# A change to a kernel

A Trainium2 kernel in raw Bass. Each change is traced through the code before it is run; then its result is given, and at the end why.

## The inputs

The reference program's inputs, by name, type and shape:

~~~text
x: float32 [5120, 64]
adj: float32 [5120, 5120]
L0_gnn_W_u: float32 [64, 64]
L0_gnn_diag_u: float32 [2048]
L0_gnn_par_u: float32 [2]
L0_gnn_W_i: float32 [64, 64]
L0_gnn_diag_i: float32 [3072]
L0_gnn_par_i: float32 [2]
L0_gnn_ln_gamma: float32 [64]
L0_gnn_ln_beta: float32 [64]
L1_gnn_W: float32 [64, 128]
~~~

## The kernel

This version passes the check below. Lines that stand in the diff are not repeated here, as marked.

~~~python
from contextlib import ExitStack
import concourse.bass as bass
from concourse import mybir
F32 = mybir.dt.float32
F32R = mybir.dt.float32r
BF16 = mybir.dt.bfloat16
ALU = mybir.AluOpType
ACT = mybir.ActivationFunctionType
AX = mybir.AxisListType
P = 128
N = 5120
D = 64
EPS = 1e-5
NT = N // P
BANK = 512
W = 256
CB = W // P
# ... lines 18 to 28 stand in the diff
RES = NB - 1
# ... lines 30 to 48 stand in the diff
        ident = sb("ident", [P, P])
        twoid = sb("twoid", [P, D])
# ... lines 51 to 65 stand in the diff
        st = sb("st", [P, 4, G, 6])
        mv = sb("mv", [P, 4, G, 2])
# ... lines 68 to 73 stand in the diff
        BACC, BFIN = 4, 6
        def bank(b, n=BANK):
            return ps[:, b * BANK:b * BANK + n]
        def tiles(b, n=G):
            return bank(b, n * D).rearrange("p (y d) -> p y d", d=D)
        yg = ps[:, YG * BANK:(YG + 2) * BANK].rearrange("p (y m d) -> p y m d", m=2, d=D)
        x_landed = [sem(f"x_landed{g}") for g in range(NG)]
# ... lines 81 to 95 stand in the diff
        hw_done = sem("hw_done")
        ef_ready = sem("ef_ready")
        eh_ready = sem("eh_ready")
        e_ready = sem("e_ready")
        xrb_ready = sem("xrb_ready")
        nat_h = sem("nat_h")
        nat_l = sem("nat_l")
        t_summed = sem("t_summed")
        t_copied = sem("t_copied")
        t_turned = sem("t_turned")
        t_high = sem("t_high")
        t_ready = sem("t_ready")
        h_summed = sem("h_summed")
# ... lines 109 to 115 stand in the diff
        hn_sd = sem("hn_sd")
        hn_ready = sem("hn_ready")
        x2_ready = sem("x2_ready")
        x2_var = sem("x2_var")
        x2_sd = sem("x2_sd")
        x2_rs = sem("x2_rs")
        f_ready = sem("f_ready")
        f_T = sem("f_T")
        fT_ready = sem("fT_ready")
# ... lines 125 to 134 stand in the diff
        final = sem("final")
        block = ctx.enter_context(nc.Block())
        def landed_a(i, g):
            return (i * (NU // SLOTS) + g // SLOTS + 1) * 16
# ... lines 139 to 176 stand in the diff
            nc.gpsimd.memset(twoid[:], 0.0).then_inc(pool_own, 1)
            nc.gpsimd.memset(zeros[:], 0.0).then_inc(consts, 1)
            nc.gpsimd.memset(eps[:], EPS).then_inc(consts, 1)
            pool.wait_ge(pool_own, 2)
            nc.gpsimd.affine_select(out=ident[:], in_=ident[:], compare_op=ALU.not_equal, fill=1.0, base=0,
                                    pattern=[[-1, P]], channel_multiplier=1).then_inc(consts, 1)
            nc.gpsimd.affine_select(out=twoid[:], in_=twoid[:], compare_op=ALU.not_equal, fill=1.0, base=0,
                                    pattern=[[-1, D]], channel_multiplier=1).then_inc(pool_own, 1)
# ... lines 185 to 213 stand in the diff
            pool.wait_ge(xrb_ready, NG)
# ... lines 215 to 233 stand in the diff
                    pe.wait_ge(h0T_ready, g)
                for y in range(G // 2):
                    mm = nc.tensor.transpose(bank(2)[:, y * P:(y + 1) * P], h0[:, g * G + 2 * y:g * G + 2 * y + 2, :],
                                             ident[:])
                mm.then_inc(h0_T, 1)
                pe.wait_ge(h0T_ready, g + 1)
                if g >= 1:
                    pe.wait_ge(ef_ready, g)
                who = 0 if g * G < UT else 1
                for y in range(G):
                    mm = nc.tensor.matmul(bank(3)[:, y * D:(y + 1) * D], fT[:, y // 2, :], wui[:, who, y % 2, :],
                                          start=True, stop=True)
                mm.then_inc(hw_done, 1)
            def sum_t(i, g):
                n = i * NU + g
                if g == 0 and not (isinstance(i, int) and i == 0):
                    pe.wait_ge(t_copied, i)
                for y in range(Y):
                    if y % 2 == 0:
                        pe.wait_ge(nat_l, n * 2 + y // 2 + 1)
                    a = (2 * g + y // 2) % 4
                    for s in range(2):
                        mm = nc.tensor.matmul(bank(TB, W), eg[:, g * Y + y, :, :], ring[:, a, s, (y % 2) * W:(y % 2 + 1) * W],
                                              start=(g == 0 and y == 0 and s == 0),
                                              stop=(g == NU - 1 and y == Y - 1 and s == 1), skip_group_check=True)
                mm.then_inc(t_summed, 1)
            def turn_t(i):
                pe.wait_ge(t_copied, i + 1)
                if not (isinstance(i, int) and i == 0):
                    pe.wait_ge(h_added, i * NS)
                for c in range(CB):
                    mm = nc.tensor.matmul(bank(ACC)[:, c * D:(c + 1) * D], tT[:, c * P:(c + 1) * P], twoid[:],
                                          start=True, stop=True)
                mm.then_inc(t_turned, 1)
            def sum_h(i, g):
                n = i * NU + g
                pe.wait_ge(piece_l, (n + 1) * CB)
                if g == 0:
                    pe.wait_ge(t_ready, i + 1)
                if g in IN_PSUM:
                    to = bank(IN_PSUM.index(g))
                else:
                    to = bank(ACC)
                    if IN_SBUF.index(g) > 0:
                        pe.wait_ge(h_added, i * NS + IN_SBUF.index(g))
                for c in range(CB):
                    for s in range(2):
                        mm = nc.tensor.matmul(to, th[:, c, :, :], kept[:, s, c, g * BANK:(g + 1) * BANK],
                                              start=(g in IN_SBUF and c == 0 and s == 0),
                                              stop=(g in IN_SBUF and c == CB - 1 and s == 1), skip_group_check=True)
                mm.then_inc(h_summed, 1)
            def turn_unit(i, g):
                n = i * NU + g
                for c in range(CB):
                    if not (isinstance(i, int) and n == 0):
# ... lines 289 to 295 stand in the diff
                    sum_t(i, g)
                    sum_h(i - 1, g)
                    turn_unit(i, g)
                turn_t(i)
            e_group(0)
            for g in range(NU):
                if g % 2 == 0:
                    pe.wait_ge(e_ready, g // 2 + 1)
                sum_t(0, g)
                turn_unit(0, g)
# ... lines 306 to 312 stand in the diff
            with pe.Fori(1, NB) as i:
                block_steps(i)
            def turn_h(c):
                units = range((c + 1) * G // Y)
                pe.wait_ge(h_copied, len([g for g in units if g in IN_PSUM]))
                pe.wait_ge(h_added, (NB - 1) * NS + len([g for g in units if g in IN_SBUF]))
                if c >= 2:
                    pe.wait_ge(hn_ready, c - 1)
                elif c == 1:
                    pe.wait_ge(piece_l, NB * NU * CB)
                for y in range(G):
                    k = c * G + y
                    mm = nc.tensor.matmul(bank(HB + c % 2)[:, y * D:(y + 1) * D], hT[:, k * P:(k + 1) * P], twoid[:],
                                          start=True, stop=True)
                mm.then_inc(h_turned, 1)
            def g_group(c):
                pe.wait_ge(f_ready, c + 1)
                if c >= 1:
                    pe.wait_ge(fT_ready, c)
                for y in range(G // 2):
                    mm = nc.tensor.transpose(bank(FB)[:, y * P:(y + 1) * P], fb[:, c % 2, 2 * y:2 * y + 2, :], ident[:])
                mm.then_inc(f_T, 1)
                pe.wait_ge(fT_ready, c + 1)
                if c >= 1:
                    pe.wait_ge(g_ready, c)
                else:
# ... lines 339 to 380 stand in the diff
                    pe.wait_ge(y_scaled, r)
                for y in range(Y):
                    mm = nc.tensor.matmul(bank(BFIN)[:, y * D:(y + 1) * D], yT[:, y * P:(y + 1) * P], twoid[:],
                                          start=True, stop=True)
                mm.then_inc(y_turned, 1)
            for g in range(Y):
                sum_h(NB - 1, g)
            for s in range(NG + LAG + 1):
                if s < NG:
                    turn_h(s)
                    for g in range(Y + 2 * s, min(Y + 2 * s + 2, NU)):
                        sum_h(NB - 1, g)
                if 0 <= s - LAG < NG:
                    g_group(s - LAG)
# ... lines 395 to 442 stand in the diff
                    act.wait_ge(hw_done, g)
                nc.scalar.copy(fT[:], bank(2).rearrange("p (y r) -> p y r", r=P)).then_inc(h0T_ready, 1)
            def e_high(g):
                act.wait_ge(ef_ready, g + 1)
                nc.scalar.copy(eg[:, g * G:(g + 1) * G, 0, :], fb[:, g % 2, :, :]).then_inc(eh_ready, 1)
            def high(i, g):
                act.wait_ge(landed[g % SLOTS], landed_a(i, g))
                if not (isinstance(i, int) and i == 0 and g < 2):
# ... lines 451 to 464 stand in the diff
                    act.wait_ge(t_turned, i)
                nc.scalar.copy(tT[:], bank(TB, W)).then_inc(t_copied, 1)
            def t_split(i):
                act.wait_ge(t_turned, i + 1)
                nc.scalar.copy(th[:, :, 0, :], tiles(ACC, CB)).then_inc(t_high, 1)
            def block_steps(i, more=True):
                for g in range(NU):
                    if g < NU - 2:
                        high(i, g + 2)
                    elif more:
                        high(i + 1, g + 2 - NU)
                    if g == NU - 1:
                        copy_t(i)
                    keep_high(i, g)
                t_split(i)
            h0_std(0)
            h0_relu(0)
            h0_std(1)
            h0T_copy(0)
            high(0, 0)
            e_high(0)
            h0_relu(1)
            high(0, 1)
            for g in range(NU):
                high(*((0, g + 2) if g < NU - 2 else (1, g + 2 - NU)))
                if g == NU - 1:
                    copy_t(0)
                keep_high(0, g)
                if g % 2 == 0 and g // 2 + 1 < NG:
                    h0T_copy(g // 2 + 1)
                    if g // 2 + 2 < NG:
                        h0_std(g // 2 + 2)
                        h0_relu(g // 2 + 2)
                    e_high(g // 2 + 1)
            t_split(0)
            with act.Fori(1, NB - 1) as i:
                block_steps(i)
            block_steps(NB - 1, more=False)
            for b, g in enumerate(IN_PSUM):
                act.wait_ge(h_summed, (NB - 1) * NU + g + 1)
                nc.scalar.copy(hT[:, g * BANK:(g + 1) * BANK], bank(b)).then_inc(h_copied, 1)
            def std(c, which, have, give):
# ... lines 507 to 520 stand in the diff
                    act.wait_ge(f_T, c + 1)
                    if c >= 1:
                        act.wait_ge(y_done, c)
                    nc.scalar.copy(fT[:], bank(FB).rearrange("p (y r) -> p y r", r=P)).then_inc(fT_ready, 1)
                if s < NG:
                    std(s, s % 2, hn_var, hn_sd)
                c = s - 2
                if 0 <= c < NG:
                    std(c, 2 + c % 2, x2_var, x2_sd)
                    act.wait_ge(x2_rs, c + 1)
                    if c >= 2:
                        act.wait_ge(f_T, c - 1)
                    for y in range(G):
                        a = nc.scalar.activation(fb[:, c % 2, y, :], xr[:, c * G + y, :], ACT.Relu,
                                                 bias=nm[:, c % 2, y:y + 1], scale=rs[:, 2 + c % 2, y:y + 1])
                    a.then_inc(f_ready, 1)
                c = s - LAG
                if 0 <= c < NG:
                    act.wait_ge(y_done, c + 1)
                    nc.scalar.copy(eg[:, c * G:(c + 1) * G, 0, :], yg[:, :, 1, :]).then_inc(gh_ready, 1)
                if s > LAG:
# ... lines 542 to 557 stand in the diff
                    if u == 1:
                        copy_y(r - 1)
                    if u == 12:
                        store(r - 1)
            copy_y(NU - 1)
            store(NU - 1)
            act.wait_ge(stored, 16 * NU)
        @block.vector
        def _(dve):
            own = [0]
            def link(ins):
# ... lines 569 to 576 stand in the diff
                link(ins)
                for y in range(G):
                    ins = nc.vector.bn_aggr(mv[:, which, y, :], st[:, which, y, :])
                ins.then_inc(give, 1)
            def reciprocal(which, have, c):
                dve.wait_ge(have, c + 1)
                link(nc.vector.reciprocal(rs[:, which, :], sd[:, which, :]))
            def neg_mean(slot, which, give):
                nc.vector.scalar_tensor_tensor(out=nm[:, slot, :], in0=mv[:, which, :, 0], scalar=-1.0,
# ... lines 586 to 597 stand in the diff
                dve.wait_ge(h0_ready, g + 1)
                e = fb[:, g % 2, :, :]
                link(nc.vector.tensor_tensor(e, tiles(3), coef[:, ks].unsqueeze(2).to_broadcast([P, G, D]), ALU.mult))
                nc.vector.tensor_tensor(e, e, h0[:, ks, :], ALU.add).then_inc(ef_ready, 1)
                dve.wait_ge(ef_ready, g + 1)
                dve.wait_ge(eh_ready, g + 1)
# ... lines 604 to 612 stand in the diff
                if g not in IN_SBUF:
# ... lines 614 to 620 stand in the diff
                                        ).then_inc(t_ready, 1)
            def block_steps(i):
                for g in range(NU):
                    add_h(i - 1, g)
                    keep_low(i, g)
# ... lines 626 to 661 stand in the diff
                if s < NG:
                    h = tiles(HB + s % 2)
                    dve.wait_ge(h_turned, s + 1)
                    moments(h, s % 2, hn_var)
                c = s - 2
                if 0 <= c < NG:
                    dve.wait_ge(x2_ready, c + 1)
                    moments(xr[:, c * G:(c + 1) * G, :], 2 + c % 2, x2_var)
# ... lines 670 to 676 stand in the diff
                    for g in range(Y + 2 * s, min(Y + 2 * s + 2, NU)):
                        add_h(NB - 1, g)
                if 0 <= c < NG:
                    reciprocal(2 + c % 2, x2_sd, c)
                    if c >= 2:
                        dve.wait_ge(f_ready, c - 1)
                    neg_mean(c % 2, 2 + c % 2, x2_rs)
                c = s - LAG
                if 0 <= c < NG:
                    dve.wait_ge(gh_ready, c + 1)
                    ks = slice(c * G, (c + 1) * G)
                    nc.vector.tensor_tensor(eg[:, ks, 1, :], yg[:, :, 1, :], eg[:, ks, 0, :].bitcast(F32), ALU.subtract)
                    nc.vector.tensor_tensor(xr[:, ks, :], yg[:, :, 0, :], xr[:, ks, :], ALU.add).then_inc(g_ready, 1)
                if s > LAG:
                    for u in range((s - LAG - 1) * 4, min((s - LAG) * 4, BU)):
                        b_low(0, u)
            link(nc.vector.tensor_reduce(rdeg[:, 0, :], degp[:], AX.X, ALU.add))
            link(nc.vector.tensor_scalar(rdeg[:, 1, :], rdeg[:, 0, :], 1.0, None, ALU.add))
            link(nc.vector.reciprocal(rdeg[:, 2, :], rdeg[:, 1, :]))
            def finish(r):
                dve.wait_ge(y_turned, r + 1)
                ks = slice(r * Y, (r + 1) * Y) if isinstance(r, int) else bass.ds(r * Y, Y)
                if not (isinstance(r, int) and r == 0):
                    dve.wait_ge(final, r)
                v = fb[:, 0, 0:Y, :]
                nc.vector.tensor_tensor(v, tiles(BFIN, Y), rdeg[:, 2, ks].unsqueeze(2).to_broadcast([P, Y, D]),
                                        ALU.mult).then_inc(y_scaled, 1)
                dve.wait_ge(y_scaled, r + 1)
                nc.vector.tensor_tensor(xr[:, ks, :], v, xr[:, ks, :], ALU.add).then_inc(final, 1)
            with dve.Fori(1, NU) as r:
                for u in range(BU):
                    b_low(r, u)
# ... lines 709 to 716 stand in the diff
    from concourse import mybir as _mybir
# ... lines 718 to 728 stand in the diff
~~~

## The check

Each version is built for the chip and then run in the instruction-level simulator with its race detector on. The run must end, and the outputs must be finite and agree with the reference within bounds. A version can fail by a data race, a semaphore race, a deadlock, NaN or inf, wrong values, a read of memory that it has not written, or a refusal by the build. The simulator fills memory that was never written with NaN and refuses most reads of bytes that still belong to an earlier tile.

## Change 1, to the kernel above

~~~diff
--- before.py
+++ after.py
@@ -18,11 +18,17 @@
 NB = N // W
 Y = BANK // P
 NU = NT // Y
-SLOTS = 5
+SLOTS = 10
 G = BANK // D
 NG = NT // G
 UT = 2048 // P
-SMALL = 14
+WUI = 0
+WBD = WUI + 4 * D
+DIAG = WBD + 4 * D
+PAR = DIAG + NT
+GAM = PAR + 4
+BET = GAM + D
+SMALL = BET + D
 IN_PSUM = [0, 2, 4, 6]
 IN_SBUF = [g for g in range(NU) if g not in IN_PSUM]
 NS = len(IN_SBUF)
@@ -30,19 +36,18 @@
 BU = NB - 1
 LAG = 3
 assert NU % SLOTS == 0 and NB % SLOTS == 0
-def build(nc, x, adj, W_u, diag_u, par_u, W_i, diag_i, par_i, gamma, beta, W1, out):
+def build(nc, x, units, units_T, small, out):
     with ExitStack() as ctx:
         def sb(name, shape, dt=F32):
             return ctx.enter_context(nc.sbuf_tensor(name, shape, dt))
         def sem(name):
             return ctx.enter_context(nc.semaphore(name))
         kept = sb("kept", [P, 2, CB, N], F32R)
-        nat = sb("nat", [P, SLOTS, Y, W])
+        nat = sb("nat", [P, SLOTS, Y * W])
         ring = sb("ring", [P, 4, 2, BANK], F32R)
         eg = sb("eg", [P, NT, 2, D], F32R)
         hT = sb("hT", [P, N])
         xr = sb("xr", [P, NT, D])
-        h0 = sb("h0", [P, NT, D])
         tT = sb("tT", [P, W])
         th = sb("th", [P, CB, 2, D], F32R)
         yT = sb("yT", [P, BANK])
@@ -51,15 +56,9 @@
         zeros = sb("zeros", [P, BANK], BF16)
         degp = sb("degp", [P, NT, NB])
         rdeg = sb("rdeg", [P, 3, NT])
-        dtab = sb("dtab", [NT, P])
         coef = sb("coef", [P, NT])
-        par = sb("par", [P, 2, 2])
         parp = sb("parp", [P, 2])
-        wui = sb("wui", [P, 2, 2, D])
-        wst = sb("wst", [P, 4, P])
-        wbd = sb("wbd", [P, 2, 2, D])
-        gam = sb("gam", [P, D])
-        bet = sb("bet", [P, D])
+        sm = sb("sm", [P, SMALL])
         eps = sb("eps", [P, 1])
         fb = sb("fb", [P, 2, G, D])
         fT = sb("fT", [P, G // 2, P])
@@ -68,6 +67,13 @@
         sd = sb("sd", [P, 4, G])
         rs = sb("rs", [P, 4, G])
         nm = sb("nm", [P, 2, G])
+        wui = sm[:, WUI:WBD].rearrange("p (w h d) -> p w h d", w=2, h=2)
+        wbd = sm[:, WBD:DIAG].rearrange("p (h m) -> p h m", h=2)
+        par = sm[:, PAR:GAM].rearrange("p (w n) -> p w n", w=2)
+        gam, bet = sm[:, GAM:BET], sm[:, BET:SMALL]
+        h0 = hT[:, 0:NT * D].rearrange("p (k d) -> p k d", d=D)
+        hn = hT[:].rearrange("p (c q) -> p c q", c=NG)[:, :, 0:G * D]
+        hn = hn.rearrange("p c (y d) -> p c y d", d=D)
         ps = ctx.enter_context(nc.psum_tensor("ps", [P, 8 * BANK], F32))
         ACC, TB, TR = 4, 5, 6
         YG, HB, FB = 2, 5, 7
@@ -81,15 +87,12 @@
         small_landed = sem("small_landed")
         landed = [sem(f"landed{s}") for s in range(SLOTS)]
         stored = sem("stored")
-        zeroed = sem("zeroed")
         consts = sem("consts")
-        tabs_T = sem("tabs_T")
-        tabs = sem("tabs")
         vec = sem("vec")
         pool_own = sem("pool_own")
         h0_var = sem("h0_var")
         h0_sd = sem("h0_sd")
-        h0_rs = sem("h0_rs")
+        h0_norm = sem("h0_norm")
         h0_ready = sem("h0_ready")
         h0_T = sem("h0_T")
         h0T_ready = sem("h0T_ready")
@@ -109,7 +112,7 @@
         h_added = sem("h_added")
         h_copied = sem("h_copied")
         piece_T = sem("piece_T")
-        piece_h = sem("piece_h")
+        piece_h = [sem(f"piece_h{c}") for c in range(CB)]
         piece_l = sem("piece_l")
         h_turned = sem("h_turned")
         hn_var = sem("hn_var")
@@ -125,10 +128,10 @@
         y_done = sem("y_done")
         gh_ready = sem("gh_ready")
         g_ready = sem("g_ready")
-        b_T = sem("b_T")
         b_h = sem("b_h")
         b_l = sem("b_l")
         b_used = sem("b_used")
+        y_summed = sem("y_summed")
         y_copied = sem("y_copied")
         y_turned = sem("y_turned")
         y_scaled = sem("y_scaled")
@@ -139,38 +142,45 @@
         def landed_b(r, u):
             per = NB // SLOTS - (u % SLOTS == SLOTS - 1)
             return (NB * NU // SLOTS + r * per + u // SLOTS + 1) * 16
-        def unit_source(rows, cols):
-            return adj[rows, cols].rearrange("(y p) c -> p y c", p=P)
+        def rows_of(dram, n):
+            return dram[n * P:(n + 1) * P, :] if isinstance(n, int) else dram[bass.ds(n * P, P), :]
         @block.sync
         def _(sp):
-            for g in range(NG):
-                sp.dma_start(xr[:, g * G:(g + 1) * G, :],
-                             x[g * G * P:(g + 1) * G * P, :].rearrange("(k p) d -> p k d", p=P)).then_inc(x_landed[g], 16)
-            def load_a(i, g, cols):
+            def load_x(g):
+                sp.dma_start(xr[:, g * G:(g + 1) * G, :], x[:, g * G:(g + 1) * G, :]).then_inc(x_landed[g], 16)
+            def load_a(i, g):
                 if not (isinstance(i, int) and i == 0 and g < SLOTS):
                     sp.wait_ge(piece_T, (i * NU + g - SLOTS + 1) * CB)
-                sp.dma_start(nat[:, g % SLOTS], unit_source(slice(g * Y * P, (g + 1) * Y * P), cols)
-                             ).then_inc(landed[g % SLOTS], 16)
-            def load_b(r, u, rows):
+                sp.dma_start(nat[:, g % SLOTS], rows_of(units, i * NU + g)).then_inc(landed[g % SLOTS], 16)
+            def load_b(r, u):
                 if isinstance(r, int) and r == 0 and u < SLOTS:
                     sp.wait_ge(piece_T, (NB * NU + u - SLOTS + 1) * CB)
                 elif u < SLOTS:
-                    before = u + NB - SLOTS if u < SLOTS - 1 else u + NB - 2 * SLOTS
-                    sp.wait_ge(b_T, (r * BU - BU + before + 1) * CB)
+                    before = u + SLOTS if u < SLOTS - 1 else u
+                    sp.wait_ge(b_l, r * BU - BU + before + 1)
                 else:
-                    sp.wait_ge(b_T, (r * BU + u - SLOTS + 1) * CB)
-                sp.dma_start(nat[:, u % SLOTS], unit_source(rows, slice(u * W, (u + 1) * W))
-                             ).then_inc(landed[u % SLOTS], 16)
-            for g in range(NU):
-                load_a(0, g, slice(0, W))
+                    sp.wait_ge(b_l, r * BU + u - SLOTS + 1)
+                sp.dma_start(nat[:, u % SLOTS], rows_of(units_T, r * BU + u)).then_inc(landed[u % SLOTS], 16)
+            load_x(0)
+            sp.dma_start(sm[:], small).then_inc(small_landed, 16)
+            load_a(0, 0)
+            load_x(1)
+            load_a(0, 1)
+            load_x(2)
+            load_a(0, 2)
+            load_x(3)
+            load_a(0, 3)
+            load_x(4)
+            for g in range(4, NU):
+                load_a(0, g)
             with sp.Fori(1, NB) as i:
                 for g in range(NU):
-                    load_a(i, g, bass.ds(i * W, W))
+                    load_a(i, g)
             for u in range(BU):
-                load_b(0, u, slice(0, Y * P))
+                load_b(0, u)
             with sp.Fori(1, NU) as r:
                 for u in range(BU):
-                    load_b(r, u, bass.ds(r * (Y * P), Y * P))
+                    load_b(r, u)
         @block.gpsimd
         def _(pool):
             nc.gpsimd.memset(ident[:], 0.0).then_inc(pool_own, 1)
@@ -185,29 +195,30 @@
             pool.wait_ge(pool_own, 3)
             nc.gpsimd.affine_select(out=twoid[:], in_=twoid[:], compare_op=ALU.not_equal, fill=1.0, base=-D,
                                     pattern=[[-1, D]], channel_multiplier=1).then_inc(consts, 1)
-            nc.gpsimd.memset(hT[:], 0.0).then_inc(consts, 1)
             own = 3
             def low(i, g):
                 for p in range(2):
                     pool.wait_ge(nat_h, (i * NU + g) * 2 + p + 1)
                     a = (2 * g + p) % 4
-                    nc.gpsimd.tensor_tensor(ring[:, a, 1, :].rearrange("p (y c) -> p y c", y=2),
-                                            nat[:, g % SLOTS, 2 * p:2 * p + 2, :],
-                                            ring[:, a, 0, :].bitcast(F32).rearrange("p (y c) -> p y c", y=2),
+                    nc.gpsimd.tensor_tensor(ring[:, a, 1, :],
+                                            nat[:, g % SLOTS, p * BANK:(p + 1) * BANK],
+                                            ring[:, a, 0, :].bitcast(F32),
                                             ALU.subtract).then_inc(nat_l, 1)
-            for g in range(NU):
-                low(0, g)
-            pool.wait_ge(small_landed, 16 * SMALL)
+            pool.wait_ge(small_landed, 16)
+            low(0, 0)
+            low(0, 1)
             for g in range(NG):
                 ks = slice(g * G, g * G + G)
                 pool.wait_ge(h0_ready, g + 1)
                 nc.gpsimd.tensor_tensor(xr[:, ks, :], xr[:, ks, :], h0[:, ks, :], ALU.add).then_inc(pool_own, 1)
                 own += 1
-                low(1, 2 * g)
-                low(1, 2 * g + 1)
+                for n in (2 * g + 2, 2 * g + 3):
+                    low(n // NU, n % NU)
                 pool.wait_ge(pool_own, own)
-                nc.gpsimd.tensor_tensor(xr[:, ks, :], xr[:, ks, :], bet[:].unsqueeze(1).to_broadcast([P, G, D]),
+                nc.gpsimd.tensor_tensor(xr[:, ks, :], xr[:, ks, :], bet.unsqueeze(1).to_broadcast([P, G, D]),
                                         ALU.add).then_inc(xrb_ready, 1)
+            for g in range(2, NU):
+                low(1, g)
             with pool.Fori(2, NB) as i:
                 for g in range(NU):
                     low(i, g)
@@ -215,19 +226,15 @@
             for c in range(NG):
                 ks = slice(c * G, c * G + G)
                 pool.wait_ge(hn_ready, c + 1)
-                nc.gpsimd.tensor_tensor(h0[:, ks, :], h0[:, ks, :], gam[:].unsqueeze(1).to_broadcast([P, G, D]),
+                nc.gpsimd.tensor_tensor(hn[:, c], hn[:, c], gam.unsqueeze(1).to_broadcast([P, G, D]),
                                         ALU.mult).then_inc(pool_own, 1)
                 own += 1
                 pool.wait_ge(pool_own, own)
-                nc.gpsimd.tensor_tensor(xr[:, ks, :], xr[:, ks, :], h0[:, ks, :], ALU.add).then_inc(x2_ready, 1)
+                nc.gpsimd.tensor_tensor(xr[:, ks, :], xr[:, ks, :], hn[:, c], ALU.add).then_inc(x2_ready, 1)
         @block.tensor
         def _(pe):
-            pe.wait_ge(consts, 5)
-            pe.wait_ge(small_landed, 16 * SMALL)
-            nc.tensor.transpose(bank(0, NT), dtab[:], ident[0:NT, 0:NT])
-            for s in range(4):
-                mm = nc.tensor.transpose(bank(1)[:, s * P:(s + 1) * P], wst[:, s, :], ident[:])
-            mm.then_inc(tabs_T, 1)
+            pe.wait_ge(consts, 4)
+            pe.wait_ge(small_landed, 16)
             def e_group(g):
                 pe.wait_ge(h0_ready, g + 1)
                 if g >= 1:
@@ -289,7 +296,7 @@
                         pe.wait_ge(piece_l, (n - 1) * CB + c + 1)
                     for y in range(Y):
                         mm = nc.tensor.transpose(bank(TR + c)[:, y * P:(y + 1) * P],
-                                                 nat[:, g % SLOTS, y, c * P:(c + 1) * P], ident[:])
+                                                 nat[:, g % SLOTS, y * W + c * P:y * W + (c + 1) * P], ident[:])
                     mm.then_inc(piece_T, 1)
             def block_steps(i):
                 for g in range(NU):
@@ -306,7 +313,6 @@
                 if g % 2 == 0 and g // 2 + 1 < NG:
                     e_group(g // 2 + 1)
             turn_t(0)
-            pe.wait_ge(tabs, 3)
             pe.wait_ge(ef_ready, NG)
             for b in range(len(IN_PSUM)):
                 nc.tensor.matmul(bank(b), zeros[:, 0:P], zeros[:], start=True, stop=False, skip_group_check=True)
@@ -339,42 +345,27 @@
                     pe.wait_ge(h_copied, len(IN_PSUM))
                 for y in range(G):
                     mm = nc.tensor.matmul(ps[:, YG * BANK + y * P:YG * BANK + (y + 1) * P], fT[:, y // 2, :],
-                                          wbd[:, y % 2, :, :], start=True, stop=True)
+                                          wbd[:, y % 2, :], start=True, stop=True)
                 mm.then_inc(y_done, 1)
-            def b_turn(r, u):
-                pe.wait_ge(landed[u % SLOTS], landed_b(r, u))
-                first = isinstance(r, int) and r == 0
-                for c in range(CB):
-                    m = u * CB + c
-                    back = 2 if first else 4
-                    if first and m < 2:
-                        pe.wait_ge(h_copied, len(IN_PSUM))
-                    elif first:
-                        pe.wait_ge(b_l, m - back + 1)
-                    else:
-                        pe.wait_ge(b_l, r * (BU * CB) + (m - back + 1))
-                    for y in range(Y):
-                        mm = nc.tensor.transpose(bank(m % back)[:, y * P:(y + 1) * P],
-                                                 nat[:, u % SLOTS, y, c * P:(c + 1) * P], ident[:])
-                    mm.then_inc(b_T, 1)
             def b_acc(r):
                 if isinstance(r, int):
                     return bank(BACC + r % 2)
                 return ps[:, bass.ds((r % 2) * BANK + BACC * BANK, BANK)]
             def b_sum(r, u):
-                pe.wait_ge(b_l, r * (BU * CB) + (u + 1) * CB)
+                pe.wait_ge(b_l, r * BU + u + 1)
                 for c in range(CB):
                     for s in range(2):
-                        mm = nc.tensor.matmul(b_acc(r), eg[:, u * CB + c, :, :], ring[:, (u * CB + c) % 4, s, :],
-                                              start=(u == 0 and c == 0 and s == 0), stop=(u == BU - 1 and c == CB - 1 and s == 1),
+                        mm = nc.tensor.matmul(b_acc(r), eg[:, u * CB + c, :, :], ring[:, u % 2 * CB + c, s, :],
+                                              start=(u == 0 and c == 0 and s == 0), stop=False,
                                               skip_group_check=True)
                 mm.then_inc(b_used, 1)
             def b_kept(r):
                 for c in range(CB):
                     for s in range(2):
                         rows = slice(r * BANK, (r + 1) * BANK) if isinstance(r, int) else bass.ds(r * BANK, BANK)
-                        nc.tensor.matmul(b_acc(r), eg[:, RES * CB + c, :, :], kept[:, s, c, rows],
-                                         start=False, stop=False, skip_group_check=True)
+                        mm = nc.tensor.matmul(b_acc(r), eg[:, RES * CB + c, :, :], kept[:, s, c, rows],
+                                              start=False, stop=(c == CB - 1 and s == 1), skip_group_check=True)
+                mm.then_inc(y_summed, 1)
             def b_finish(r):
                 pe.wait_ge(y_copied, r + 1)
                 if not (isinstance(r, int) and r == 0):
@@ -395,48 +386,25 @@
                 if s > LAG:
                     pe.wait_ge(g_ready, s - LAG)
                     for u in range((s - LAG - 1) * 4, min((s - LAG) * 4, BU)):
-                        b_turn(0, u)
-                        if u >= 1:
-                            b_sum(0, u - 1)
+                        b_sum(0, u)
             b_kept(0)
-            b_sum(0, BU - 1)
             with pe.Fori(1, NU) as r:
                 for u in range(BU):
-                    b_turn(r, u)
-                    if u >= 1:
-                        b_sum(r, u - 1)
+                    b_sum(r, u)
                     if u == 3:
                         b_finish(r - 1)
                 b_kept(r)
-                b_sum(r, BU - 1)
             b_finish(NU - 1)
         @block.scalar
         def _(act):
-            def small(dst, src):
-                act.dma_start(dst, src).then_inc(small_landed, 16)
-            small(dtab[0:UT, :], diag_u.rearrange("(k p) -> k p", p=P))
-            small(dtab[UT:NT, :], diag_i.rearrange("(k p) -> k p", p=P))
-            small(par[:, 0, :], par_u.partition_broadcast(P))
-            small(par[:, 1, :], par_i.partition_broadcast(P))
-            small(gam[:], gamma.partition_broadcast(P))
-            small(bet[:], beta.partition_broadcast(P))
-            act.wait_ge(zeroed, 2)
-            for s, w in enumerate((W_u, W_i)):
-                small(wui[0:D, s, 0, :], w)
-                small(wui[D:P, s, 1, :], w)
-            for s in range(2):
-                small(wst[0:D, 2 * s, 0:D], W1[:, s * D:(s + 1) * D])
-                small(wst[0:D, 2 * s + 1, D:P], W1[:, s * D:(s + 1) * D])
-            act.wait_ge(consts, 5)
+            act.wait_ge(consts, 4)
             def h0_std(g):
                 act.wait_ge(h0_var, g + 1)
                 nc.scalar.activation(sd[:, g % 2, :], mv[:, g % 2, :, 1], ACT.Sqrt, bias=eps[:]).then_inc(h0_sd, 1)
             def h0_relu(g):
-                act.wait_ge(h0_rs, g + 1)
-                for y in range(G):
-                    a = nc.scalar.activation(h0[:, g * G + y, :], xr[:, g * G + y, :], ACT.Relu,
-                                             bias=nm[:, g % 2, y:y + 1], scale=rs[:, g % 2, y:y + 1])
-                a.then_inc(h0_ready, 1)
+                act.wait_ge(h0_norm, g + 1)
+                ks = slice(g * G, (g + 1) * G)
+                nc.scalar.activation(h0[:, ks, :], h0[:, ks, :], ACT.Relu).then_inc(h0_ready, 1)
             def h0T_copy(g):
                 act.wait_ge(h0_T, g + 1)
                 if g >= 1:
@@ -451,14 +419,14 @@
                     act.wait_ge(t_summed, i * NU + g - 1)
                 for y in range(Y):
                     a = (2 * g + y // 2) % 4
-                    ins = nc.scalar.activation(ring[:, a, 0, (y % 2) * W:(y % 2 + 1) * W], nat[:, g % SLOTS, y, :],
+                    ins = nc.scalar.activation(ring[:, a, 0, (y % 2) * W:(y % 2 + 1) * W], nat[:, g % SLOTS, y * W:(y + 1) * W],
                                                ACT.Copy, accum_out=degp[:, g * Y + y, bass.ds(i, 1)])
                     if y % 2 == 1:
                         ins.then_inc(nat_h, 1)
             def keep_high(i, g):
-                for c in range(CB):
+                for c in range(CB if isinstance(i, int) and i == 0 else 1):
                     act.wait_ge(piece_T, (i * NU + g) * CB + c + 1)
-                    nc.scalar.copy(kept[:, 0, c, g * BANK:(g + 1) * BANK], bank(TR + c)).then_inc(piece_h, 1)
+                    nc.scalar.copy(kept[:, 0, c, g * BANK:(g + 1) * BANK], bank(TR + c)).then_inc(piece_h[c], 1)
             def copy_t(i):
                 act.wait_ge(t_summed, (i + 1) * NU)
                 if not (isinstance(i, int) and i == 0):
@@ -507,14 +475,14 @@
                 act.wait_ge(have, c + 1)
                 nc.scalar.activation(sd[:, which, :], mv[:, which, :, 1], ACT.Sqrt, bias=eps[:]).then_inc(give, 1)
             def b_high(r, u):
-                first = isinstance(r, int) and r == 0
-                back = 2 if first else 4
-                if not (first and u < 2):
+                act.wait_ge(landed[u % SLOTS], landed_b(r, u))
+                if isinstance(r, int) and r == 0 and u < 2:
+                    act.wait_ge(t_summed, NB * NU)
+                else:
                     act.wait_ge(b_used, r * BU + u - 1)
-                for c in range(CB):
-                    m = u * CB + c
-                    act.wait_ge(b_T, r * (BU * CB) + m + 1)
-                    nc.scalar.copy(ring[:, m % 4, 0, :], bank(m % back)).then_inc(b_h, 1)
+                m = u % 2 * CB
+                nc.scalar.copy(ring[:, m:m + CB, 0, :], nat[:, u % SLOTS].rearrange("p (c n) -> p c n", c=CB)
+                               ).then_inc(b_h, 1)
             for s in range(NG + LAG + 1):
                 c = s - LAG
                 if 0 <= c < NG:
@@ -542,16 +510,15 @@
                     for u in range((s - LAG - 1) * 4, min((s - LAG) * 4, BU)):
                         b_high(0, u)
             def copy_y(r):
-                act.wait_ge(b_used, (r + 1) * BU)
+                act.wait_ge(y_summed, r + 1)
                 if not (isinstance(r, int) and r == 0):
                     act.wait_ge(y_turned, r)
                 src = bank(BACC + r % 2) if isinstance(r, int) else ps[:, bass.ds((r % 2) * BANK + BACC * BANK, BANK)]
                 nc.scalar.copy(yT[:], src).then_inc(y_copied, 1)
             def store(r):
                 act.wait_ge(final, r + 1)
-                rows = slice(r * BANK, (r + 1) * BANK) if isinstance(r, int) else bass.ds(r * BANK, BANK)
                 ks = slice(r * Y, (r + 1) * Y) if isinstance(r, int) else bass.ds(r * Y, Y)
-                act.dma_start(out[rows, :].rearrange("(y p) d -> p y d", p=P), xr[:, ks, :]).then_inc(stored, 16)
+                act.dma_start(out[:, ks, :], xr[:, ks, :]).then_inc(stored, 16)
             with act.Fori(1, NU) as r:
                 for u in range(BU):
                     b_high(r, u)
@@ -569,8 +536,6 @@
                 own[0] += 1
                 ins.then_inc(vec, 1)
                 dve.wait_ge(vec, own[0])
-            nc.vector.memset(wui[:], 0.0).then_inc(zeroed, 1)
-            nc.vector.memset(wst[:], 0.0).then_inc(zeroed, 1)
             def moments(src, which, give):
                 for y in range(G):
                     ins = nc.vector.bn_stats(st[:, which, y, :], src[:, y, :])
@@ -586,12 +551,14 @@
                                                in1=rs[:, which, :], op0=ALU.mult, op1=ALU.mult).then_inc(give, 1)
             def h0_moments(g):
                 dve.wait_ge(x_landed[g], 16)
-                if g >= 2:
-                    dve.wait_ge(h0_ready, g - 1)
                 moments(xr[:, g * G:(g + 1) * G, :], g % 2, h0_var)
-            def h0_scale(g):
+            def h0_normal(g):
                 reciprocal(g % 2, h0_sd, g)
-                neg_mean(g % 2, g % 2, h0_rs)
+                for y in range(G):
+                    k = g * G + y
+                    ins = nc.vector.tensor_scalar(h0[:, k, :], xr[:, k, :], mv[:, g % 2, y, 0:1], rs[:, g % 2, y:y + 1],
+                                                  ALU.subtract, ALU.mult)
+                ins.then_inc(h0_norm, 1)
             def make_e(g):
                 ks = slice(g * G, (g + 1) * G)
                 dve.wait_ge(hw_done, g + 1)
@@ -604,9 +571,12 @@
                 nc.vector.tensor_tensor(eg[:, ks, 1, :], e, eg[:, ks, 0, :].bitcast(F32), ALU.subtract
                                         ).then_inc(e_ready, 1)
             def keep_low(i, g):
+                to = slice(g * BANK, (g + 1) * BANK)
                 for c in range(CB):
-                    dve.wait_ge(piece_h, (i * NU + g) * CB + c + 1)
-                    to = slice(g * BANK, (g + 1) * BANK)
+                    if c == 1 and not (isinstance(i, int) and i == 0):
+                        dve.wait_ge(piece_T, (i * NU + g) * CB + 2)
+                        nc.vector.tensor_copy(kept[:, 0, 1, to], bank(TR + 1)).then_inc(piece_h[1], 1)
+                    dve.wait_ge(piece_h[c], i * NU + g + 1)
                     nc.vector.tensor_tensor(kept[:, 1, c, to], bank(TR + c), kept[:, 0, c, to].bitcast(F32),
                                             ALU.subtract).then_inc(piece_l, 1)
             def add_h(i, g):
@@ -614,7 +584,10 @@
                     return
                 dve.wait_ge(h_summed, i * NU + g + 1)
                 to = hT[:, g * BANK:(g + 1) * BANK]
-                nc.vector.tensor_tensor(to, bank(ACC), to, ALU.add).then_inc(h_added, 1)
+                if isinstance(i, int) and i == 0:
+                    nc.vector.tensor_copy(to, bank(ACC)).then_inc(h_added, 1)
+                else:
+                    nc.vector.tensor_tensor(to, bank(ACC), to, ALU.add).then_inc(h_added, 1)
             def t_split(i):
                 dve.wait_ge(t_high, i + 1)
                 nc.vector.tensor_tensor(th[:, :, 1, :], tiles(ACC, CB), th[:, :, 0, :].bitcast(F32), ALU.subtract
@@ -626,36 +599,30 @@
                 t_split(i)
             h0_moments(0)
             h0_moments(1)
-            h0_scale(0)
-            h0_scale(1)
-            dve.wait_ge(small_landed, 16 * SMALL)
+            h0_normal(0)
+            h0_normal(1)
+            dve.wait_ge(small_landed, 16)
             link(nc.vector.tensor_tensor(parp[:], par[:, :, 0], par[:, :, 1], ALU.mult))
-            dve.wait_ge(tabs_T, 1)
-            nc.vector.tensor_copy(wbd[:].rearrange("p h m d -> p m h d"),
-                                  bank(1).rearrange("p (m h c) -> p m h c", m=2, c=P)[:, :, :, 0:D]).then_inc(tabs, 1)
-            nc.vector.tensor_scalar(coef[:, 0:UT], bank(0, UT), parp[:, 0:1], None, ALU.mult).then_inc(tabs, 1)
-            nc.vector.tensor_scalar(coef[:, UT:NT], bank(0, NT)[:, UT:NT], parp[:, 1:2], None, ALU.mult
-                                    ).then_inc(tabs, 1)
-            dve.wait_ge(tabs, 3)
+            nc.vector.tensor_scalar(coef[:, 0:UT], sm[:, DIAG:DIAG + UT], parp[:, 0:1], None, ALU.mult)
+            link(nc.vector.tensor_scalar(coef[:, UT:NT], sm[:, DIAG + UT:DIAG + NT], parp[:, 1:2], None, ALU.mult))
             make_e(0)
             for g in range(NU):
                 keep_low(0, g)
                 if g % 2 == 0 and g // 2 + 2 < NG:
                     h0_moments(g // 2 + 2)
-                    h0_scale(g // 2 + 2)
+                    h0_normal(g // 2 + 2)
                 if g % 2 == 0 and g // 2 + 1 < NG:
                     make_e(g // 2 + 1)
             t_split(0)
-            with dve.Fori(1, NB) as i:
+            dve.wait_ge(xrb_ready, NG)
+            block_steps(1)
+            with dve.Fori(2, NB) as i:
                 block_steps(i)
             def b_low(r, u):
-                back = 2 if isinstance(r, int) and r == 0 else 4
-                for c in range(CB):
-                    m = u * CB + c
-                    dve.wait_ge(b_h, r * (BU * CB) + m + 1)
-                    nc.vector.tensor_tensor(ring[:, m % 4, 1, :], bank(m % back), ring[:, m % 4, 0, :].bitcast(F32),
-                                            ALU.subtract).then_inc(b_l, 1)
-            dve.wait_ge(xrb_ready, NG)
+                dve.wait_ge(b_h, r * BU + u + 1)
+                m = u % 2 * CB
+                nc.vector.tensor_tensor(ring[:, m:m + CB, 1, :], nat[:, u % SLOTS].rearrange("p (c n) -> p c n", c=CB),
+                                        ring[:, m:m + CB, 0, :].bitcast(F32), ALU.subtract).then_inc(b_l, 1)
             for g in range(Y):
                 add_h(NB - 1, g)
             for s in range(NG + LAG + 1):
@@ -670,7 +637,7 @@
                 if s < NG:
                     reciprocal(s % 2, hn_sd, s)
                     for y in range(G):
-                        ins = nc.vector.tensor_scalar(h0[:, s * G + y, :], h[:, y, :],
+                        ins = nc.vector.tensor_scalar(hn[:, s, y, :], h[:, y, :],
                                                       mv[:, s % 2, y, 0:1], rs[:, s % 2, y:y + 1],
                                                       ALU.subtract, ALU.mult)
                     ins.then_inc(hn_ready, 1)
@@ -709,8 +676,30 @@
                     if u == 8:
                         finish(r - 1)
             finish(NU - 1)
-_INS = ['x', 'adj', 'L0_gnn_W_u', 'L0_gnn_diag_u', 'L0_gnn_par_u', 'L0_gnn_W_i', 'L0_gnn_diag_i',
-        'L0_gnn_par_i', 'L0_gnn_ln_gamma', 'L0_gnn_ln_beta', 'L1_gnn_W']
+def laid_out(x, adj, L0_gnn_W_u, L0_gnn_diag_u, L0_gnn_par_u, L0_gnn_W_i, L0_gnn_diag_i, L0_gnn_par_i,
+             L0_gnn_ln_gamma, L0_gnn_ln_beta, L1_gnn_W):
+    import numpy as np
+    adj = np.asarray(adj)
+    small = np.zeros((P, SMALL), np.asarray(x).dtype)
+    for n, w in enumerate((L0_gnn_W_u, L0_gnn_W_i)):
+        small[0:D, WUI + 2 * n * D:WUI + (2 * n + 1) * D] = w
+        small[D:P, WUI + (2 * n + 1) * D:WUI + (2 * n + 2) * D] = w
+    for m in range(2):
+        wt = np.asarray(L1_gnn_W)[:, m * D:(m + 1) * D].T
+        small[0:D, WBD + m * D:WBD + (m + 1) * D] = wt
+        small[D:P, WBD + (2 + m) * D:WBD + (3 + m) * D] = wt
+    small[:, DIAG:PAR] = np.concatenate([L0_gnn_diag_u, L0_gnn_diag_i]).reshape(NT, P).T
+    small[:, PAR:PAR + 2] = L0_gnn_par_u
+    small[:, PAR + 2:GAM] = L0_gnn_par_i
+    small[:, GAM:BET] = L0_gnn_ln_gamma
+    small[:, BET:SMALL] = L0_gnn_ln_beta
+    return {
+        "x": np.ascontiguousarray(np.asarray(x).reshape(NT, P, D).transpose(1, 0, 2)),
+        "units": np.ascontiguousarray(adj.reshape(NU, Y, P, NB, W).transpose(3, 0, 2, 1, 4)).reshape(NB * NU * P, Y * W),
+        "units_T": np.ascontiguousarray(
+            adj.reshape(NU, BANK, NB, CB, P)[:, :, :BU].transpose(0, 2, 4, 3, 1)).reshape(NU * BU * P, CB * BANK),
+        "small": small,
+    }
 def kernel(**inputs):
     import numpy as _np
     import concourse.bacc as _bacc
@@ -718,11 +707,11 @@
     from concourse.bass_utils import run_bass_kernel_spmd as _run
     nc = _bacc.Bacc("TRN2", target_bir_lowering=False, num_devices=1)
     arrays, args = {}, []
-    for name in _INS:
-        a = _np.ascontiguousarray(inputs[name])
+    for name, a in laid_out(**inputs).items():
         arrays[f"in_{name}"] = a
         args.append(nc.dram_tensor(f"in_{name}", a.shape, _mybir.dt.from_np(a.dtype), kind="ExternalInput").ap())
-    args.append(nc.dram_tensor("out", (N, D), _mybir.dt.float32, kind="ExternalOutput").ap())
+    args.append(nc.dram_tensor("out", (P, NT, D), _mybir.dt.float32, kind="ExternalOutput").ap())
     build(nc, *args)
     r = _run(nc, [arrays], core_ids=[0])
-    return r.results[0]["out"]
+    out = _np.asarray(r.results[0]["out"])
+    return _np.ascontiguousarray(out.transpose(1, 0, 2)).reshape(N, D)
~~~

### Trace

1. The diff in order.
- Constants: `SLOTS` 5→10, `SMALL` becomes a column layout.
- SBUF: `nat` doubles, `h0` and `hn` become views of `hT`, the small tables become views of `sm`.
- Semaphores: `h0_norm` and `y_summed` are new, `piece_h` becomes a list, `b_T`, `tabs` and `zeroed` go.
- SP: loads come from `units`, `units_T`, `small`; slot reuse in phase B waits on `b_l`.
- Pool: `low` order changes, the `hT` memset goes, `gam`/`bet` are views.
- PE: table transposes and `b_turn` go; `b_sum` waits one `b_l` per unit and reads ring slots `u % 2 * CB + c`; `b_kept` increments `y_summed`.
- ACT: in-place relu; `keep_high` does c=0 only from block 1; `b_high` reads `nat` directly; `copy_y` waits on `y_summed`.
- DVE: `h0_normal`, the c=1 copy, a first-block copy in `add_h`, `xrb_ready` moved up, `b_low` reads `nat`.
- Host: layouts.

2. Constants: NT=40, NB=20, NU=10, G=8, NG=5, BU=19, CB=2. The assert holds, since 10%10 = 20%10 = 0. SMALL = 256+256+40+4+64+64 = 684 columns.

3. Space in bytes per partition: kept 81920, nat 40960, ring 16384, eg 20480, hT 20480, xr 10240 gives 190464. tT 1024, th 1024, yT 2048 gives 194560. ident 512, twoid 256, zeros 1024, degp 3200, rdeg 480, coef 160, parp 8 gives 200200. sm 2736, eps 4, fb 4096, fT 2048, st 768, mv 256, sd 128, rs 128, nm 64 gives 210428. The Trainium skill's SBUF page leaves about 208 KiB usable, so it fits with about 2,400 to spare.

4. Do the layouts match? `units` rows run (i, g, p) with columns (y, c), which is what `nat[..., y*W + ...]` reads. `units_T` rows run (r, u, p) with columns (c, n), 2·512 wide, matching the `p (c n)` view. They match.

5. Is `h0` in `hT` overwritten too early? `h0` is columns 0..2559; `add_h(0, 1)` writes 512..1023. Pool's read of h0 precedes `xrb_ready`, and DVE waits `xrb_ready, NG` before `block_steps(1)`. The PE transposes precede `hw_done`, which `make_e` awaits. Closed.

6. Can that wait deadlock? Pool's last trip g=4 runs `low(1,0)` and `low(1,1)` before `xrb_ready` 5. These need ACT `high(1,0)` (t_summed≥9) and `high(1,1)` (t_summed≥10). `sum_t(0,9)` needs `low(0,9)`, done at Pool g=3 after h0_ready 4. ACT gives that at prologue g=2, before either `high`. No cycle.

7. `h0_moments` lost its `h0_ready` wait. ACT no longer reads `rs` or `nm` here. It reads `mv` in `h0_std`, and `h0_normal` waited on `h0_sd` before the next overwrite. Closed. Pool alters `xr` only after `h0_ready`, which follows `h0_norm`.

8. `consts` at 4: zeros, eps, ident, twoid. No uninitialised `hT` is added to, because `add_h(0, g)` copies. `hn[:, s]` covers columns s*1024..+511, written after `h_turned` s+1, when `turn_h(s)` has read 1024 columns of that chunk. Closed.

9. Has `piece_h[1]` two writers? ACT makes 10 increments in block 0; DVE waits for the tenth, then alone increments from block 1. Its write to `kept[:, 0, 1]` waits `piece_T`, which PE signals after `sum_h(i-1, g)`, and the PSUM page says matmuls complete in program order. Closed.

10. SP slots. Phase A: `load_a(1,0)` waits piece_T 2, so unit 0 is turned, and `sum_t` before it had waited `nat_l`, hence ACT and Pool have read. Phase B: r=0,u=10 waits b_l≥1; r=1,u=0 waits b_l≥19-19+10+1=11, the unit 10 in slot 0; u=8 waits 19; u=9 waits 10. `landed_b(1,0)` = (20+2+0+1)*16 = 368, right for two loads per round. `nat` reuse is ordered.

11. Now the ring in phase B. Writer: `m = u % 2 * CB`, `nc.scalar.copy(ring[:, m:m + CB, 0, :], ...)`. Readers: `b_low` and `b_sum`. Guard: `act.wait_ge(b_used, r * BU + u - 1)`.
 - r=0,u=0 and 1: t_summed≥200, all phase A readers finished.
 - r=0,u=2: m=0, b_used≥1, so unit 0 is done. Good.
 - r=0,u=18: m=0, b_used≥17, so unit 16 is done. Good.
 - r=1,u=0: m=0 again, because BU=19 is odd. The wait is b_used≥18, so units 0..17 are done. The last user of ring slots 0 and 1 is unit 18, whose count is 19.

12. Is the round crossing closed by something else? Before the change `b_high` also waited `b_T` at `r * (BU * CB) + m + 1`; PE issued `b_turn(1, 0)` after `b_sum(0, BU - 1)`, so in-order matmul completion covered the reuse. That wait and `b_turn` are removed. What remains for `b_high(1, 0)` is `landed[0]` ≥368, whose load needs only b_l≥11, and b_used≥18. `copy_y(0)`, with its `y_summed` wait, comes after `b_high(1, 1)` on ACT. None names `b_sum(0, 18)` or b_l 19.

13. Following it through: PE finishes `b_sum(0,17)`, b_used becomes 18, and goes to `b_sum(0,18)`, four matmuls reading `ring[:, 0..1, 0/1, :]`. ACT, having finished `b_high(0,18)`, is released by that same 18 and writes `ring[:, 0:2, 0, :]`. DVE's `b_low(0,18)` reads those bytes too, without order against ACT. Later round edges repeat it: r=2,u=0 waits 37, while unit 18 of round 1 is count 38.

14. Remaining places. `b_high(1,1)` waits 19 and uses slots 2,3 last used by unit 17: fine. `b_sum(2,0)` in bank 4 follows `b_high(2,0)`, after `copy_y(0)` on ACT: fine. Removing `tabs` frees banks 0 and 1 of any other user.

15. Forecast: the allocation, startup and phase A hold up. The first fault is the unordered ACT write of ring slots 0 and 1 at the round 0 to round 1 edge, against PE and DVE reads of unit 18. The missing order exists on every schedule, so the race detector should report it; wrong values would only be its consequence.

Verdict before the run: it fails with a data race (chance of passing: 4 in 100).

### Result

The version failed with a data race.

~~~text
RaceCondition: Single-core race (core 0)
WRITE(ring) without proper synchronization with prior op READ(ring) which is DVE instruction #1117, but this WRITE is only synchronized with DVE instructions through #1116.
Prior Instruction I-3661 : DVE TensorTensor wait:S[b_h]>=19 out=[dt.float32r@ring_set+512:[[4096, 128], [1024, 2], [1, 512]]] in=[dt.float32@nat_set+8192:[[10240, 128], [1, 1024]], dt.float32@ring_set:[[4096, 128], [1024, 2], [1, 512]]] op=AluOpType.subtract  update:S[b_l]++1
Current Instruction I-2738 : ACT TensorCopy wait:S[b_used]>=R[Activation_tmp_2735] out=[dt.float32r@ring_set:[[4096, 128], [1024, 2], [1, 512]]] in=[dt.float32@nat_set:[[10240, 128], [1, 1024]]]  update:S[b_h]++1
~~~

## Trying a fix

Steps 11 to 13 found it: I-2738 is `b_high(1, 0)`, released at `b_used` 18, and I-3661 is `b_low(0, 18)`, waiting `b_h` 19. `u = 0` of each later round must wait for all `r * BU` earlier units; the other units already wait enough.

~~~diff
--- before.py
+++ after.py
@@ -480,5 +480,5 @@
                     act.wait_ge(t_summed, NB * NU)
                 else:
-                    act.wait_ge(b_used, r * BU + u - 1)
+                    act.wait_ge(b_used, r * BU + max(u - 1, 0))
                 m = u % 2 * CB
                 nc.scalar.copy(ring[:, m:m + CB, 0, :], nat[:, u % SLOTS].rearrange("p (c n) -> p c n", c=CB)
~~~

At `u = 0` the wait becomes `r * BU`, 19 for round 1, so `b_sum(0, 18)` and, through its `b_l` wait, `b_low(0, 18)` precede the write. No cycle arises: `b_sum(r - 1, 18)` needs only `b_high` calls issued earlier on ACT. Counts for other `u` stay the same, and no space is added. The remaining risk is a second fault in the later rounds that the first race hid, which the recount of `nat` and the banks makes unlikely. Chance of passing: 88 in 100.

The patched version passed the check.

The patched version passed, which bears out the missing count; it was not run on a chip. The patch cures the fault and gives up only the unsafe overlap. One claim is too narrow: "needs only `b_high` calls". `b_low` and, for `r` of 2 or more, the earlier `b_finish(r - 2)` on PE are also needed; the latter waits for `copy_y(r - 2)`, which ACT issues before `b_high(r, 0)`, so no cycle arises.

## Why change 1 failed

A buffer may be rewritten only after its last readers, and the alternation `u % 2` restarts at each round while BU = 19 is odd. In the kernel before the change, the `b_T` wait and PE's program order guarded this edge; the tensor page of the Trainium skill says matmuls complete in program order. A chip is exposed too: the architecture page calls unsynchronised engine access to one memory a real hazard (corruption not run).

The trace in hindsight. Step 11 decided it, step 12 correctly found that the removed protection had no replacement, and step 13 named both readers. The message confirms the DVE reader; the PE one follows from the code but is not reported. The counts recompute: 210428 bytes, 368 for `landed_b(1, 0)`, 37 against 38 at round 2. The last sentence of step 14 is too wide: banks 0 and 1 still serve `sum_h` for units 0 and 2, and their phase B user went with `b_turn`, not with `tabs`. The patched version's pass supports the closed doubts on start-up, the `hT` views and the space in the build and simulator; it settles nothing about the chip.

To carry over. When a change removes a stage or a wait that guarded a reused buffer, recompute the remaining wait for every reuse, the edge between rounds included. Do this above all where the round length, here 19, is not a multiple of the number of buffers, here 2.
